# A change to a kernel

A Trainium2 kernel in Tile for eight cores. Each change is traced through the code before it is run; then its result is given, and at the end why.

## The inputs

From the reference program:

~~~python
kernel_name = 'mk_cond_seq_d2_seqx_r4_0ddc69'
~~~

The reference program's inputs, by name, type and shape, before any split over the cores:

~~~text
x: bfloat16 [4, 512, 256]
cond_1024: bfloat16 [4, 256]
L0_cond_ln1_w: bfloat16 [256]
L0_cond_ln1_b: bfloat16 [256]
L0_cond_ln2_w: bfloat16 [256]
L0_cond_ln2_b: bfloat16 [256]
L0_cond_wq: bfloat16 [256, 256]
L0_cond_bq: bfloat16 [256]
L0_cond_wk: bfloat16 [256, 256]
L0_cond_bk: bfloat16 [256]
L0_cond_wv: bfloat16 [256, 256]
L0_cond_bv: bfloat16 [256]
L0_cond_wo: bfloat16 [256, 256]
L0_cond_bo: bfloat16 [256]
L0_cond_wt_attn: bfloat16 [256, 512]
L0_cond_bt_attn: bfloat16 [512]
L0_cond_wt_ffn: bfloat16 [256, 512]
L0_cond_bt_ffn: bfloat16 [512]
L0_cond_w1: bfloat16 [256, 1024]
L0_cond_b1: bfloat16 [1024]
L0_cond_w2: bfloat16 [1024, 256]
L0_cond_b2: bfloat16 [256]
L1_cond_Wm: bfloat16 [256, 1536]
L1_cond_bm: bfloat16 [1536]
L1_cond_Lam_re: bfloat16 [64]
L1_cond_Lam_im: bfloat16 [64]
L1_cond_B_re: bfloat16 [64, 256]
L1_cond_B_im: bfloat16 [64, 256]
L1_cond_C_re: bfloat16 [256, 64]
L1_cond_C_im: bfloat16 [256, 64]
L1_cond_D_diag: bfloat16 [256]
L1_cond_log_step: bfloat16 [64]
L1_cond_Wc: bfloat16 [256, 512]
L1_cond_bc: bfloat16 [512]
L1_cond_W1: bfloat16 [256, 1024]
L1_cond_b1: bfloat16 [1024]
L1_cond_W2: bfloat16 [1024, 256]
L1_cond_b2: bfloat16 [256]
~~~

## The kernel

This version passes the check below.

~~~python
import contextlib
import ml_dtypes
import numpy as np
from concourse import bass, mybir
F32 = mybir.dt.float32
BF = mybir.dt.bfloat16
I32 = mybir.dt.int32
AF = mybir.ActivationFunctionType
ALU = mybir.AluOpType
AX = mybir.AxisListType
ENG = mybir.EngineType
EPS = 1e-5
MAGIC = 12582912.0
TWO_PI = float(2 * np.pi * (1 - 1e-6))
def input_shard_spec():
    return {
        "x": (("core_a", "core_b"), None, None),
        "cond_1024": (("core_a", "core_b"), None),
    }
def _consts():
    c = np.zeros((128, 450), np.float32)
    c[:, 0:128] = np.eye(128)
    for p in range(128):
        c[p, 128 + (p + 64) % 128] = 1.0
    c[0, 256:384] = 1.0
    for h in range(2):
        c[:, 384 + 32 * h:400 + 32 * h] = np.arange(1, 17)
        c[:, 400 + 32 * h:416 + 32 * h] = 16 * np.arange(16) + 256 * h
    c[0:64, 448] = 1.0
    c[64:, 448] = -1.0
    c[:, 449] = 1.0
    return c.astype(ml_dtypes.bfloat16)
def _selector():
    c = np.zeros((8, 2, 4, 128), np.float32)
    for r in range(8):
        c[r, r // 4, r % 4, :] = 1.0
    return c.reshape(8, 1024).astype(ml_dtypes.bfloat16)
def kernel(tc, ins, outs):
    nc = tc.nc
    out = outs[0]
    V, S, G, P = nc.vector, nc.scalar, nc.gpsimd, nc.tensor
    with contextlib.ExitStack() as es:
        sb = es.enter_context(tc.tile_pool(name="sb", bufs=1))
        wk2 = es.enter_context(tc.tile_pool(name="wk2", bufs=2))
        wk4 = es.enter_context(tc.tile_pool(name="wk4", bufs=4))
        PS = bass.MemoryType.PSUM
        psS = es.enter_context(tc.tile_pool(name="psS", bufs=4, space=PS))
        psT = es.enter_context(tc.tile_pool(name="psT", bufs=3, space=PS))
        psA = es.enter_context(tc.tile_pool(name="psA", bufs=1, space=PS))
        psM = psT
        wkp9 = es.enter_context(tc.tile_pool(name="wkp9", bufs=9))
        es.enter_context(tc.manual_schedule())
        def T(name, shape, dtype=F32):
            return sb.tile(shape, dtype, name=name)
        def wview(key):
            return ins[key][:, :].rearrange("(t p) n -> p t n", p=128)
        def rview(key, lo=0, n=None):
            r = ins[key][:] if n is None else ins[key][lo:lo + n]
            return r.rearrange("(o n) -> o n", o=1)
        def chunks(key, lo=0, n=None):
            r = ins[key][:] if n is None else ins[key][lo:lo + n]
            return r.rearrange("(t p) -> t p", p=128)
        cst = T("cst", [128, 450], BF)
        ident = cst[:, 0:128]
        swp = cst[:, 128:256]
        e0 = cst[:, 256:384]
        sg = cst[:, 448:449]
        RC1 = T("RC1", [128, 128], BF)
        RC2 = T("RC2", [128, 128], BF)
        BP = T("BP", [128, 1280], BF)
        SEL = T("SEL", [128, 2, 512], BF)
        BC = T("BC", [128, 2, 128], BF)
        wqp = T("wqp", [128, 2, 16, 32], BF)
        wkp = T("wkp", [128, 2, 16, 32], BF)
        V.memset(RC1[:], 0.0)
        V.memset(RC1[32:36, :].rearrange("p (j d) -> p j d", d=32)[:, :, 16:17], 1.0)
        V.memset(RC2[:], 0.0)
        ones1 = T("ones1", [1, 1], BF)
        V.memset(ones1[:], 1.0)
        mhalf = T("mhalf", [128, 2])
        V.memset(mhalf[:], -0.5)
        ebase = T("ebase", [128, 1])
        V.memset(ebase[:], float(np.e))
        hsel = T("hsel", [128, 2])
        V.memset(hsel[:, 0:1], 0.0)
        V.memset(hsel[:, 1:2], 1.0)
        V.memset(wqp[:], 0.0)
        V.memset(wkp[:], 0.0)
        V.memset(BP[:], 0.0)
        V.memset(BC[:], 0.0)
        G.memset(SEL[:], 0.0)
        x_sb = T("x_sb", [128, 4, 256], BF)
        cond_r = T("cond_r", [1, 256], BF)
        R3 = T("R3", [3, 64], BF)
        lam = T("lam", [128, 3])
        wta = T("wta", [128, 2, 512], BF)
        wk_s = T("wk_s", [128, 2, 256], BF)
        wq_s = T("wq_s", [128, 2, 256], BF)
        wv_s = T("wv_s", [128, 2, 256], BF)
        wo_s = T("wo_s", [128, 2, 256], BF)
        wtf = T("wtf", [128, 2, 512], BF)
        Wm_s = T("Wm_s", [128, 2, 1536], BF)
        Wc_s = T("Wc_s", [128, 2, 512], BF)
        w1_s = T("w1_s", [128, 2, 1024], BF)
        w2_s = T("w2_s", [128, 8, 256], BF)
        W1_s = T("W1_s", [128, 2, 1024], BF)
        W2_s = T("W2_s", [128, 8, 256], BF)
        Bst = T("Bst", [128, 256], BF)
        Cst = T("Cst", [128, 2, 3, 64], BF)
        B2_r = T("B2_r", [1, 256], BF)
        cdram = nc.inline_tensor(_consts(), name="cst_tab")
        sdram = nc.inline_tensor(_selector(), name="sel_tab")
        D = nc.sync.dma_start
        Dg = G.dma_start
        def padded(t):
            return t.rearrange("p (j d) -> p j d", d=32)[:, :, 0:16]
        D(out=x_sb[:], in_=ins["x"][0].rearrange("(t p) d -> p t d", p=128))
        S.dma_start(out=cond_r[:], in_=ins["cond_1024"][:, :])
        D(out=cst[:], in_=cdram[:, :])
        S.dma_start(out=wta[:], in_=wview("L0_cond_wt_attn"))
        Dg(out=RC1[64:68, :], in_=chunks("L0_cond_bt_attn"))
        Dg(out=RC1[68:70, :], in_=chunks("L0_cond_ln1_w"))
        Dg(out=RC1[70:72, :], in_=chunks("L0_cond_ln1_b"))
        D(out=wk_s[:], in_=wview("L0_cond_wk"))
        S.dma_start(out=wq_s[:], in_=wview("L0_cond_wq"))
        D(out=padded(RC1[0:4, :]), in_=ins["L0_cond_bq"][:].rearrange("(g j d) -> g j d", g=4, j=4))
        S.dma_start(out=padded(RC1[32:36, :]), in_=ins["L0_cond_bk"][:].rearrange("(g j d) -> g j d", g=4, j=4))
        for i, key in enumerate(("L1_cond_log_step", "L1_cond_Lam_im", "L1_cond_Lam_re")):
            D(out=R3[i:i + 1, :], in_=rview(key))
        D(out=wv_s[:], in_=wview("L0_cond_wv"))
        D(out=wtf[:], in_=wview("L0_cond_wt_ffn"))
        D(out=Wm_s[:], in_=wview("L1_cond_Wm"))
        D(out=Wc_s[:], in_=wview("L1_cond_Wc"))
        Dg(out=BP[0:1, 0:256], in_=rview("L0_cond_bv"))
        Dg(out=RC2[0:4, :], in_=chunks("L0_cond_bt_ffn"))
        Dg(out=RC2[4:14, :], in_=chunks("L1_cond_bm", 0, 1280))
        Dg(out=RC2[14:18, :], in_=chunks("L1_cond_bc"))
        D(out=RC2[18:20, :], in_=chunks("L0_cond_ln2_w"))
        D(out=RC2[20:22, :], in_=chunks("L0_cond_ln2_b"))
        D(out=RC2[22:24, :], in_=chunks("L1_cond_D_diag"))
        D(out=BP[0:1, 768:1024], in_=rview("L1_cond_bm", 1280, 256))
        D(out=W2_s[:], in_=wview("L1_cond_W2"))
        D(out=B2_r[:], in_=rview("L1_cond_b2"))
        D(out=Bst[0:64, :], in_=ins["L1_cond_B_re"][:, :])
        D(out=Bst[64:128, :], in_=ins["L1_cond_B_im"][:, :])
        D(out=Cst[:, :, 0, :], in_=wview("L1_cond_C_re"))
        D(out=Cst[:, :, 1, :], in_=wview("L1_cond_C_im"))
        D(out=wo_s[:], in_=wview("L0_cond_wo"))
        D(out=BP[0:1, 256:512], in_=rview("L0_cond_bo"))
        D(out=w1_s[:], in_=wview("L0_cond_w1"))
        D(out=BC[0:8, 0, :], in_=chunks("L0_cond_b1"))
        D(out=SEL[0:8, :, :].rearrange("p a b -> p (a b)"), in_=sdram[:, :])
        D(out=w2_s[:], in_=wview("L0_cond_w2"))
        D(out=BP[0:1, 512:768], in_=rview("L0_cond_b2"))
        D(out=W1_s[:], in_=wview("L1_cond_W1"))
        D(out=BC[0:8, 1, :], in_=chunks("L1_cond_b1"))
        half_v = V.partition_id() & 1
        half_g = G.partition_id() & 1
        half_pe = P.partition_id() & 1
        slot = V.partition_id() & 6
        hm = T("hm", [128, 1])
        Ms = T("Ms", [128, 8, 128], BF)
        G.memset(Ms[:], 0.0)
        Vau = T("Vau", [128, 4, 16, 17], BF)
        G.memset(Vau[:, :, :, 16:17], 1.0)
        S.preload_act_table_set("trig_and_small")
        rv = T("rv", [128, 8, 2])
        evs = [T(f"ev{q}", [128, 8, 256], BF) for q in range(2)]
        yo = [T(f"yo{q}", [128, 256], BF) for q in range(2)]
        cc = es.enter_context(tc.collective(replica_groups=[list(range(8))], shared_outs=[rv[:], evs[0][:], evs[1][:]], sems=3))
        def gts(o, a, s1, op0, s2=None, op1=None, eng=None):
            eng = eng or G
            if op1 is None:
                eng.tensor_scalar(out=o, in0=a, scalar1=s1, scalar2=None, op0=op0)
            else:
                eng.tensor_scalar(out=o, in0=a, scalar1=s1, scalar2=s2, op0=op0, op1=op1)
        def gtt(o, a, b, op, eng=None):
            (eng or G).tensor_tensor(out=o, in0=a, in1=b, op=op)
        mv1 = T("mv1", [128, 4, 2])
        rs1 = T("rs1", [128, 4])
        ve1 = T("ve1", [128, 4])
        xh = T("xh", [128, 4, 256], BF)
        tps = psT.tile([128, 8], F32, name="tps", tag="T")
        for c in range(2):
            P.matmul(tps[:, c:c + 1], cond_r[0:1, c * 128:(c + 1) * 128], ones1[:], start=True, stop=True)
        tT = T("tT", [128, 2], BF)
        S.copy(tT[:], tps[:, 0:2])
        for b in range(2):
            for t in (2 * b, 2 * b + 1):
                st = wk4.tile([128, 6], F32, name="st")
                V.bn_stats(out=st[:], in_=x_sb[:, t, :])
                V.bn_aggr(out=mv1[:, t, :], in_=st[:])
            gts(ve1[:, 2 * b:2 * b + 2], mv1[:, 2 * b:2 * b + 2, 1], EPS, ALU.add, eng=V)
            gtt(rs1[:, 2 * b:2 * b + 2], ve1[:, 2 * b:2 * b + 2], mhalf[:, 0:2], ALU.pow)
        c1p = psT.tile([128, 8], F32, name="c1p", tag="T")
        for i in range(4):
            for k in range(2):
                P.matmul(c1p[:, i:i + 1], wta[:, k, i * 128:(i + 1) * 128], tT[:, k:k + 1], start=(k == 0), stop=(k == 1))
        r1p = psT.tile([128, 128], BF, name="r1p", tag="T")
        P.transpose(r1p[:], RC1[:], ident)
        r1 = T("r1", [128, 72])
        S.copy(r1[:], r1p[:, 0:72])
        lmp = psA.tile([128, 4], F32, name="lmp", tag="A")
        for o in (0, 64):
            P.matmul(lmp[o:o + 64, 0:3], R3[:], cst[0:3, 0:3], start=True, stop=True)
        S.copy(lam[:], lmp[:, 0:3])
        md1 = T("md1", [128, 4])
        m1 = T("m1", [128, 4])
        tmp1 = T("tmp1", [128, 2])
        bq4 = T("bq4", [128, 4])
        bkc = r1[:, 32:36]
        V.tensor_tensor(out=md1[:], in0=c1p[:, 0:4], in1=r1[:, 64:68], op=ALU.add)
        V.tensor_copy(out=wkp[:, :, :, 0:16], in_=wk_s[:].rearrange("p t (h d) -> p t h d", d=16))
        V.scalar_tensor_tensor(out=m1[:, 0:2], in0=md1[:, 2:4], scalar=1.0, in1=r1[:, 68:70], op0=ALU.add, op1=ALU.mult)
        V.scalar_tensor_tensor(out=tmp1[:], in0=md1[:, 2:4], scalar=1.0, in1=r1[:, 70:72], op0=ALU.add, op1=ALU.mult)
        V.tensor_copy(out=wqp[:, :, :, 0:16], in_=wq_s[:].rearrange("p t (h d) -> p t h d", d=16))
        V.tensor_tensor(out=m1[:, 2:4], in0=tmp1[:], in1=md1[:, 0:2], op=ALU.add)
        dtc = T("dtc", [128, 1])
        th = T("th", [128, 1])
        ph = T("ph", [128, 2, 32])
        phr = T("phr", [128, 2, 32])
        E = T("E", [128, 2, 32])
        cs1 = E[:, :, 0]
        lr, li = lam[:, 2:3], lam[:, 1:2]
        lrc = T("lrc", [128, 1])
        it1 = T("it1", [128, 256])
        gtt(dtc[:], ebase[:], lam[:, 0:1], ALU.pow)
        gts(th[:], li, dtc[:], ALU.mult, float(1.0 / (2 * np.pi)), ALU.mult)
        gts(ph[:, 1, :], cst[:, bass.ds(half_g * 32 + 384, 32)], th[:], ALU.mult)
        gts(ph[:, 0, :], ph[:, 1, :], 0.25, ALU.add)
        gts(phr[:], ph[:], MAGIC, ALU.add, MAGIC, ALU.subtract)
        gtt(ph[:], ph[:], phr[:], ALU.subtract)
        gtt(lrc[:], lr, dtc[:], ALU.mult)
        gts(bq4[:], r1[:, 0:4], 0.25, ALU.mult)
        xnT = T("xnT", [128, 2, 512], BF)
        tps_ = []
        wrm = psT.tile([128, 512], F32, name="wrm", tag="T")
        for b in range(2):
            tp = psS.tile([128, 2, 256], BF, name=f"tp1_{b}", tag="S")
            if b == 0:
                for i in range(4):
                    P.matmul(wrm[:], cst[:, 0:128], x_sb[:, 2:4, :].rearrange("p a b -> p (a b)"), start=True, stop=True)
            for t in (2 * b, 2 * b + 1):
                V.tensor_scalar(out=xh[:, t, :], in0=x_sb[:, t, :], scalar1=mv1[:, t, 0:1], scalar2=rs1[:, t:t + 1],
                                op0=ALU.subtract, op1=ALU.mult)
                for d in range(2):
                    P.transpose(tp[:, d, (t % 2) * 128:(t % 2 + 1) * 128], xh[:, t, d * 128:(d + 1) * 128], ident)
            cs_ = slice(b * 256, b * 256 + 256)
            S.activation(xnT[:, 0, cs_], tp[:, 0, :], AF.Identity, scale=m1[:, 0:1], bias=m1[:, 2:3])
            tps_.append((tp, cs_))
        for tp, cs_ in tps_:
            V.tensor_scalar(out=xnT[:, 1, cs_], in0=tp[:, 1, :], scalar1=m1[:, 1:2], scalar2=m1[:, 3:4], op0=ALU.mult, op1=ALU.add)
        QT = T("QT", [128, 4, 256], BF)
        KA = T("KA", [128, 4, 512], BF)
        QA = T("QA", [128, 8, 128], BF)
        def proj(g, qeng):
            kp = psT.tile([128, 512], F32, name=f"kp{g}", tag="T")
            qp = psT.tile([128, 256], F32, name=f"qp{g}", tag="T")
            for k in range(2):
                P.matmul(kp[:], wkp[:, k, 4 * g:4 * g + 4, :].rearrange("p h d -> p (h d)"), xnT[:, k, :], start=(k == 0), stop=(k == 1))
            for k in range(2):
                P.matmul(qp[:], wqp[:, k, 4 * g:4 * g + 4, :].rearrange("p h d -> p (h d)"),
                         xnT[:, k, bass.ds(half_pe * 256, 256)], start=(k == 0), stop=(k == 1))
            S.activation(KA[:, g, :], kp[:], AF.Identity, bias=bkc[:, g:g + 1])
            if qeng is V:
                V.tensor_scalar(out=QT[:, g, :], in0=qp[:], scalar1=0.25, scalar2=bq4[:, g:g + 1], op0=ALU.mult, op1=ALU.add)
            else:
                S.activation(QT[:, g, :], qp[:], AF.Identity, scale=0.25, bias=bq4[:, g:g + 1])
        def vproj(tt):
            vp = psT.tile([128, 2, 256], F32, name=f"vp{tt}", tag="T")
            for i in range(2):
                t = 2 * tt + i
                P.matmul(vp[:, i, :], e0, BP[:, 0:256], start=True, stop=False)
                for k in range(2):
                    P.matmul(vp[:, i, :], xnT[:, k, t * 128:(t + 1) * 128], wv_s[:, k, :], start=False, stop=(k == 1))
            S.copy(Vau[:, 2 * tt:2 * tt + 2, :, 0:16], vp[:].rearrange("p t (h d) -> p t h d", d=16))
        def smm(u, js):
            qt, g = u // 4, u % 4
            for j in js:
                p = slice(32 * j, 32 * j + 32)
                s = psS.tile([128, 512], F32, name=f"s{u}_{j}", tag="S")
                P.matmul(s[:], QT[p, g, qt * 128:(qt + 1) * 128], KA[p, g, :], start=True, stop=True)
                sbank[(u, j)] = s
        def smax(u, js=range(4)):
            for j in js:
                V.tensor_reduce(out=Ms[:, u, 32 * j + 16:32 * j + 17], in_=sbank.pop((u, j))[:], axis=AX.X, op=ALU.max, negate=True)
        sbank = {}
        def aug(u, lo=0, hi=128, warm=2):
            qt, g = u // 4, u % 4
            qa = psT.tile([128, 512], F32, name=f"qa{u}_{lo}", tag="T")
            for i in range(warm):
                P.matmul(qa[:], ident, KA[:, g, :], start=True, stop=True)
            P.matmul(qa[:, 0:128], ident, QT[:, g, qt * 128:(qt + 1) * 128], start=True, stop=False)
            P.matmul(qa[:, 0:128], Ms[:, u, :], ident, start=False, stop=True)
            S.copy(QA[lo:hi, u, :], qa[lo:hi, 0:128])
        def scores(u, j0):
            g = u % 4
            Ts = [psT.tile([128, 4, 128], F32, name=f"T{u}_{j0 + i}", tag="T") for i in range(2)]
            for k in range(4):
                for i in range(2):
                    p = slice(32 * (j0 + i), 32 * (j0 + i) + 32)
                    P.matmul(Ts[i][:, k, :], KA[p, g, k * 128:(k + 1) * 128], QA[p, u, :], start=True, stop=True)
            for i in range(2):
                PT = wkp9.tile([128, 4, 128], BF, name="PT")
                S.activation(PT[:], Ts[i][:], AF.Exp)
                pts[(u, j0 + i)] = PT
        pts = {}
        def av(u, js):
            qt, g = u // 4, u % 4
            if A[qt] is None:
                A[qt] = psA.tile([128, 16, 17], F32, name=f"A{qt}", tag="A")
            for j in js:
                h = 4 * g + j
                PT = pts.pop((u, j))
                for k in range(4):
                    P.matmul(A[qt][:, h, :], PT[:, k, :], Vau[:, k, h, :], start=(k == 0), stop=(k == 3))
        A = [None, None]
        md = T("md", [128, 18])
        q1 = T("q1", [128, 18])
        m2 = T("m2", [128, 4])
        m4 = T("m4", [128, 4])
        diagG = T("diagG", [128, 2, 128], BF)
        diagD = T("diagD", [128, 2, 128], BF)
        CS = T("CS", [128, 2, 256])
        Crp = T("Crp", [128, 2, 256], BF)
        rc = T("rc", [128, 1])
        BT = T("BT", [128, 2, 256], BF)
        Wc1 = T("Wc1", [128, 256], BF)
        Wc2 = T("Wc2", [128, 256], BF)
        W2g = T("W2g", [128, 8, 256], BF)
        zl = T("zl", [128, 256])
        Pl = T("Pl", [128, 2, 256], BF)
        uT = T("uT", [128, 2, 256], BF)
        Y = [None, None]
        def ln_a(Yt):
            st = wk4.tile([128, 6], F32, name="st")
            V.bn_stats(out=st[:], in_=Yt[:])
            mv = wk4.tile([128, 2], F32, name="mv")
            V.bn_aggr(out=mv[:], in_=st[:])
            ve = wk4.tile([128, 1], F32, name="ve")
            gts(ve[:], mv[:, 1:2], EPS, ALU.add, eng=V)
            rs = wk4.tile([128, 1], F32, name="rs")
            gtt(rs[:], ve[:], mhalf[:, 0:1], ALU.pow)
            return mv, rs
        def ln_b(Yt, mr):
            xa = wk2.tile([128, 256], BF, name="xa")
            V.tensor_scalar(out=xa[:], in0=Yt[:], scalar1=mr[0][:, 0:1], scalar2=mr[1][:], op0=ALU.subtract, op1=ALU.mult)
            return xa
        def tr_mm(xa, name):
            tp = psS.tile([128, 2, 128], BF, name=name, tag="S")
            for d in range(2):
                P.transpose(tp[:, d, :], xa[:, d * 128:(d + 1) * 128], ident)
            return tp
        def tr_ev(tp, dst, scale, bias, act):
            for d in range(2):
                if act and d == 1:
                    S.activation(dst[:, d, :], tp[:, d, :], AF.Identity, scale=scale[:, d:d + 1], bias=bias[:, d:d + 1])
                else:
                    V.tensor_scalar(out=dst[:, d, :], in0=tp[:, d, :], scalar1=scale[:, d:d + 1], scalar2=bias[:, d:d + 1],
                                    op0=ALU.mult, op1=ALU.add)
        def ffn_pre(lay, q, name, warm=0):
            F = psT.tile([128, 4, 128], F32, name=f"{name}_{q}", tag="T")
            Ff = F[:].rearrange("p a b -> p (a b)")
            for i in range(warm):
                P.matmul(Ff, ident, KA[:, 0, :], start=True, stop=True)
            P.matmul(Ff, BC[:, lay, :], SEL[:, q, :], start=True, stop=True)
            return F
        def ffn_up(F, hn, w1, q):
            for i in range(4):
                f = 4 * q + i
                for k in range(2):
                    P.matmul(F[:, i, :], w1[:, k, f * 128:(f + 1) * 128], hn[:, k, :], start=False, stop=(k == 1), skip_group_check=True)
        def gelu(hT, F, q, func):
            S.activation(hT[:, q], F[:], func)
        def ffn_dn(hT, q, w2, bcol, Yt):
            if q == 0:
                P.matmul(Yt[:], e0, BP[:, bcol:bcol + 256], start=False, stop=False, skip_group_check=True)
            for i in range(4):
                f = 4 * q + i
                P.matmul(Yt[:], hT[:, q, i, :], w2[:, f, :], start=False, stop=(f == 7), skip_group_check=True)
        def y_init(qt):
            Y[qt] = psS.tile([128, 256], F32, name=f"Y{qt}", tag="S")
            P.matmul(Y[qt][:], ident, x_sb[:, bass.ds(half_pe * 2 + qt, 1), :].rearrange("p a b -> p (a b)"), start=True, stop=False)
            P.matmul(Y[qt][:], e0, BP[:, 256:512], start=False, stop=False)
        def ot_ev(tp, qt):
            oT = wk2.tile([128, 2, 128], BF, name="oT")
            V.tensor_copy(out=oT[:], in_=tp[:])
            for k in range(2):
                P.matmul(Y[qt][:], oT[:, k, :], wo_s[:, k, :], start=False, stop=(k == 1))
        def s5_up(qt):
            qs = slice(qt * 128, (qt + 1) * 128)
            up = psS.tile([128, 2, 128], F32, name=f"up{qt}", tag="S")
            for i in range(2):
                for k in range(2):
                    P.matmul(up[:, i, :], BT[:, k, i * 128:(i + 1) * 128], uT[:, k, qs], start=(k == 0), stop=(k == 1))
            return up
        def s5_rot(up, qt):
            qs = slice(qt * 128, (qt + 1) * 128)
            t12 = wk2.tile([128, 2, 128], F32, name="t12")
            V.tensor_tensor(out=t12[:], in0=up[:], in1=CS[:, :, qs], op=ALU.mult)
            return t12
        def s5_scan(t12, qt):
            qs = slice(qt * 128, (qt + 1) * 128)
            w = wk2.tile([128, 128], F32, name="w")
            V.tensor_tensor(out=w[:], in0=t12[:, 0, :], in1=t12[:, 1, :], op=ALU.add)
            V.tensor_tensor_scan(out=zl[:, qs], data0=rc[:].broadcast_to([128, 128]), data1=w[:],
                                 initial=(0.0 if qt == 0 else zl[:, 127:128]), op0=ALU.mult, op1=ALU.add)
        def s5_out(qt):
            qs = slice(qt * 128, (qt + 1) * 128)
            V.tensor_tensor(out=Pl[:, :, qs], in0=CS[:, :, qs],
                            in1=zl[:, qs].rearrange("p (o l) -> p o l", o=1).broadcast_to([128, 2, 128]), op=ALU.mult)
            Yt = Y[qt]
            for d in range(2):
                P.matmul(Yt[:, d * 128:(d + 1) * 128], uT[:, d, qs], diagD[:, d, :], start=False, stop=False, skip_group_check=True)
            P.matmul(Yt[:], Pl[:, 0, qs], Wc1[:], start=False, stop=False, skip_group_check=True)
            P.matmul(Yt[:], Pl[:, 1, qs], Wc2[:], start=False, stop=False, skip_group_check=True)
        def pre_exp():
            S.activation(rc[:], lrc[:], AF.Exp)
            rpow = T("rpow", [128, 256])
            S.activation(rpow[:], it1[:], AF.Exp, scale=lrc[:])
            return rpow
        def pre_cols():
            c2p = psM.tile([128, 18], F32, name="c2p", tag="T")
            def cv(i, W, c0):
                for k in range(2):
                    P.matmul(c2p[:, i:i + 1], W[:, k, c0:c0 + 128], tT[:, k:k + 1], start=(k == 0), stop=(k == 1))
            for i in range(4):
                cv(i, wtf, i * 128)
            for i in range(10):
                cv(4 + i, Wm_s, i * 128)
            for i in range(4):
                cv(14 + i, Wc_s, i * 128)
            c2r = T("c2r", [128, 18])
            S.copy(c2r[:], c2p[:])
            r2p = psM.tile([128, 128], BF, name="r2p", tag="T")
            P.transpose(r2p[:], RC2[:], ident)
            r2 = T("r2", [128, 24])
            S.copy(r2[:], r2p[:, 0:24])
            gtt(md[:], c2r[:], r2[:, 0:18], ALU.add)
            gts(q1[:], md[:], 1.0, ALU.add)
            gtt(m2[:, 0:2], q1[:, 2:4], r2[:, 18:20], ALU.mult)
            m2t = T("m2t", [128, 2])
            gtt(m2t[:], q1[:, 2:4], r2[:, 20:22], ALU.mult)
            gtt(m2[:, 2:4], m2t[:], md[:, 0:2], ALU.add)
            gtt(m4[:, 0:2], q1[:, 14:16], q1[:, 12:14], ALU.mult)
            m4t = T("m4t", [128, 2])
            gtt(m4t[:], q1[:, 12:14], md[:, 16:18], ALU.mult)
            gtt(m4[:, 2:4], m4t[:], md[:, 10:12], ALU.add)
            gD = T("gD", [128, 2])
            gtt(gD[:], md[:, 8:10], r2[:, 22:24], ALU.mult)
            gD_ref.append(gD)
        gD_ref = []
        def pre_diag():
            for d in range(2):
                gts(diagG[:, d, :], ident, md[:, 8 + d:9 + d], ALU.mult)
                gts(diagD[:, d, :], ident, gD_ref[0][:, d:d + 1], ALU.mult)
        def pre_tables(rpow):
            Ea = E[:, :, 16:32].rearrange("p c (a o) -> p c a o", o=1)
            Eb = E[:, :, 0:16].rearrange("p c (o b) -> p c o b", o=1)
            def ab(ca, cb):
                return Ea[:, ca].broadcast_to([128, 16, 16]), Eb[:, cb].broadcast_to([128, 16, 16])
            tq = T("tq", [128, 4, 256])
            for i, (ca, cb) in enumerate(((0, 0), (1, 1), (1, 0), (0, 1))):
                a, b = ab(ca, cb)
                gtt(tq[:, i, :].rearrange("p (a b) -> p a b", a=16), a, b, ALU.mult)
            gtt(CS[:, 0, :], tq[:, 0, :], tq[:, 1, :], ALU.subtract)
            gtt(CS[:, 1, :], tq[:, 2, :], tq[:, 3, :], ALU.add)
            rph = T("rph", [128, 256])
            gts(rph[:], rpow[:], hm[:], ALU.mult)
            for i in range(2):
                gtt(Crp[:, i, :], CS[:, i, :], rph[:], ALU.mult)
        def pre_B():
            nr = T("nr", [128, 2])
            gts(nr[:, 0:1], cs1[:, 0:1], rc[:], ALU.mult, -1.0, ALU.add)
            gts(nr[:, 1:2], cs1[:, 1:2], rc[:], ALU.mult)
            den = T("den", [128, 4])
            gtt(den[:, 0:1], lr, lr, ALU.mult)
            gtt(den[:, 1:2], li, li, ALU.mult)
            gtt(den[:, 2:3], den[:, 0:1], den[:, 1:2], ALU.add)
            rden = T("rden", [128, 1])
            V.reciprocal(out=rden[:], in_=den[:, 2:3])
            gg = T("gg", [128, 6])
            gtt(gg[:, 0:1], nr[:, 0:1], lr, ALU.mult)
            gtt(gg[:, 1:2], nr[:, 1:2], li, ALU.mult)
            gtt(gg[:, 0:1], gg[:, 0:1], gg[:, 1:2], ALU.add)
            gtt(gg[:, 2:3], nr[:, 1:2], lr, ALU.mult)
            gtt(gg[:, 3:4], nr[:, 0:1], li, ALU.mult)
            gtt(gg[:, 2:3], gg[:, 2:3], gg[:, 3:4], ALU.subtract)
            gre = T("gre", [128, 1])
            gim = T("gim", [128, 1])
            gtt(gre[:], gg[:, 0:1], rden[:], ALU.mult)
            gtt(gim[:], gg[:, 2:3], rden[:], ALU.mult)
            sgim = T("sgim", [128, 1])
            gtt(sgim[:], gim[:], sg, ALU.mult)
            ngre = T("ngre", [128, 1])
            gts(ngre[:], gre[:], sg, ALU.mult, -1.0, ALU.mult)
            Gb = T("Gb", [128, 256], BF)
            gt1 = T("gt1", [128, 4, 128])
            gts(gt1[:, 0, :], swp, sgim[:], ALU.mult)
            gts(gt1[:, 1, :], swp, ngre[:], ALU.mult)
            gts(gt1[:, 2, :], ident, gre[:], ALU.mult)
            gts(gt1[:, 3, :], ident, gim[:], ALU.mult)
            gtt(Gb[:].rearrange("p (a b) -> p a b", a=2), gt1[:, 0:2, :], gt1[:, 2:4, :], ALU.add)
            Gb_ref.append(Gb)
        Gb_ref = []
        def pre_B2():
            bp = psT.tile([128, 2, 256], F32, name="bp", tag="T")
            for d in range(2):
                P.matmul(bp[:, d, :], Bst[:, d * 128:(d + 1) * 128], Gb_ref[0][:], start=True, stop=True)
            V.tensor_copy(out=BT[:], in_=bp[:])
        def pre_C():
            sg2 = T("sg2", [128, 1])
            G.tensor_copy(out=Cst[:, :, 2, :], in_=Cst[:, :, 0, :])
            gts(sg2[:], sg, 2.0, ALU.mult)
            return sg2
        def pre_C2(sg2):
            wp = psT.tile([128, 2, 256], F32, name="wcp", tag="T")
            for i in range(2):
                for d in range(2):
                    P.matmul(wp[:, i, d * 128:(d + 1) * 128], Cst[:, d, i:i + 2, :].rearrange("p a b -> p (a b)"), diagG[:, d, :], start=True, stop=True)
            V.tensor_scalar(out=Wc1[:], in0=wp[:, 0, :], scalar1=sg2[:], scalar2=None, op0=ALU.mult)
            V.tensor_scalar(out=Wc2[:], in0=wp[:, 1, :], scalar1=-2.0, scalar2=None, op0=ALU.mult)
        def pre_gf():
            tTb = T("tTb", [128, 2, 128], BF)
            S.copy(tTb[:], tT[:].rearrange("p (k o) -> p k o", o=1).broadcast_to([128, 2, 128]))
            gfp = psT.tile([128, 256], F32, name="gfp", tag="T")
            P.matmul(gfp[:], e0, BP[:, 768:1024], start=True, stop=False)
            for k in range(2):
                P.matmul(gfp[:], tTb[:, k, :], Wm_s[:, k, 1280:1536], start=False, stop=(k == 1))
            gf = T("gf", [128, 256], BF)
            S.copy(gf[:], gfp[:])
            return gf
        def pre_W2(gf):
            for f in range(8):
                gtt(W2g[:, f, :], W2_s[:, f, :], gf[:], ALU.mult)
            gtt(BP[0:1, 1024:1280], B2_r[:], gf[0:1, :], ALU.mult)
        proj(0, V)
        S.activation(E[:], ph[:], AF.Sin, scale=TWO_PI)
        S.preload_act_table_set("exp_and_others")
        smm(0, (0, 1, 2, 3))
        smax(0)
        proj(1, S)
        vproj(0)
        vproj(1)
        G.iota(it1[:], pattern=[[1, 256]], base=1, channel_multiplier=0, allow_small_or_imprecise_dtypes=True)
        V.tensor_copy(out=hm[:], in_=hsel[:, bass.ds(half_v, 1)])
        smm(1, (0, 1))
        rpow = pre_exp()
        Asb = T("Asb", [128, 16, 17])
        rec0 = T("rec0", [128, 16])
        on0 = T("on0", [128, 16, 16], BF)
        for u in range(8):
            if u < 7:
                aug(u)
                smm(u + 1, (2, 3))
                smax(u + 1)
                scores(u, 0)
                if u < 2:
                    proj(u + 2, S)
                if u == 2:
                    pre_cols()
                    pre_B()
                if u == 3:
                    gf = pre_gf()
                    pre_tables(rpow)
                    pre_diag()
                    sg2 = pre_C()
                if u == 5:
                    S.copy(Asb[:], A[0][:])
                    V.reciprocal(out=rec0[:], in_=Asb[:, :, 16])
                    gtt(on0[:], Asb[:, :, 0:16], rec0[:].rearrange("p (h o) -> p h o", o=1).broadcast_to([128, 16, 16]), ALU.mult)
                    pre_W2(gf)
                scores(u, 2)
                if u < 6:
                    smm(u + 2, (0, 1))
                if u > 0:
                    if u == 5:
                        av(4, (0, 1))
                    av(u - 1, (2, 3))
                if u != 4:
                    av(u, (0, 1))
                if u == 6:
                    ot0 = psT.tile([128, 2, 128], BF, name="ot0", tag="T")
                    for d in range(2):
                        P.transpose(ot0[:, d, :], on0[:].rearrange("p h d -> p (h d)")[:, d * 128:(d + 1) * 128], ident)
            else:
                aug(u, 0, 64)
                scores(u, 0)
                av(6, (2, 3))
                aug(u, 64, 128, warm=1)
                scores(u, 2)
        y_init(0)
        ot_ev(ot0, 0)
        mr = ln_a(Y[0])
        av(7, (0, 1))
        pre_B2()
        x0 = ln_b(Y[0], mr)
        S.preload_act_table_set("gelu_and_others")
        hn0 = wk2.tile([128, 2, 128], BF, name="hn")
        tp = tr_mm(x0, "ha0")
        tr_ev(tp, hn0, m2[:, 0:2], m2[:, 2:4], False)
        av(7, (2, 3))
        rec1 = T("rec1", [128, 16])
        on1 = T("on1", [128, 16, 16], BF)
        V.reciprocal(out=rec1[:], in_=A[1][:, :, 16])
        V.tensor_tensor(out=on1[:], in0=A[1][:, :, 0:16], in1=rec1[:].rearrange("p (h o) -> p h o", o=1).broadcast_to([128, 16, 16]), op=ALU.mult)
        F0 = [ffn_pre(0, 0, "fa0"), None]
        ffn_up(F0[0], hn0, w1_s, 0)
        hT0 = wk2.tile([128, 2, 4, 128], BF, name="hT")
        gelu(hT0, F0[0], 0, AF.Gelu)
        y_init(1)
        ot1 = tr_mm(on1[:].rearrange("p h d -> p (h d)"), "ot1")
        F0[1] = ffn_pre(0, 1, "fa0")
        ffn_up(F0[1], hn0, w1_s, 1)
        gelu(hT0, F0[1], 1, AF.Gelu)
        ot_ev(ot1, 1)
        mr1 = ln_a(Y[1])
        ffn_dn(hT0, 0, w2_s, 512, Y[0])
        ffn_dn(hT0, 1, w2_s, 512, Y[0])
        x1 = ln_b(Y[1], mr1)
        F1 = [ffn_pre(0, q, "fa1", 2 * q) for q in range(2)]
        hn1 = wk2.tile([128, 2, 128], BF, name="hn")
        tp = tr_mm(x1, "ha1")
        tr_ev(tp, hn1, m2[:, 0:2], m2[:, 2:4], True)
        mr0 = ln_a(Y[0])
        hT1 = wk2.tile([128, 2, 4, 128], BF, name="hT")
        for q in range(2):
            ffn_up(F1[q], hn1, w1_s, q)
            gelu(hT1, F1[q], q, AF.Gelu)
        xb0 = ln_b(Y[0], mr0)
        tp = tr_mm(xb0, "ub0")
        tr_ev(tp, uT[:, :, 0:128], q1[:, 6:8], md[:, 4:6], False)
        up0 = s5_up(0)
        ffn_dn(hT1, 0, w2_s, 512, Y[1])
        ffn_dn(hT1, 1, w2_s, 512, Y[1])
        t12 = s5_rot(up0, 0)
        mr1 = ln_a(Y[1])
        s5_scan(t12, 0)
        xb1 = ln_b(Y[1], mr1)
        tp = tr_mm(xb1, "ub1")
        tr_ev(tp, uT[:, :, 128:256], q1[:, 6:8], md[:, 4:6], True)
        S.preload_act_table_set("gelu_apprx_tanh_and_others")
        up1 = s5_up(1)
        pre_C2(sg2)
        t12 = s5_rot(up1, 1)
        s5_scan(t12, 1)
        zin = T("zin", [128, 1])
        Pc = T("Pc", [128, 2, 256], BF)
        cc.remote_dma_broadcast_einops(rv[:], zl[:, 254:256], remote_sem=cc.sems[0], repeat="R p f -> S p R f")
        for qt in range(2):
            s5_out(qt)
        cc.wait_inc(cc.sems[0], 16, acquire=[rv[:]])
        V.tensor_copy(out=zin[:], in_=rv[:, bass.ds(slot, 1), 1:2].rearrange("p a b -> p (a b)"))
        for qt in range(2):
            qs = slice(qt * 128, (qt + 1) * 128)
            V.tensor_scalar(out=Pc[:, :, qs], in0=Crp[:, :, qs], scalar1=zin[:], scalar2=None, op0=ALU.mult)
        mrs = []
        for qt in range(2):
            qs = slice(qt * 128, (qt + 1) * 128)
            P.matmul(Y[qt][:], Pc[:, 0, qs], Wc1[:], start=False, stop=False, skip_group_check=True)
            P.matmul(Y[qt][:], Pc[:, 1, qs], Wc2[:], start=False, stop=True, skip_group_check=True)
            mrs.append(ln_a(Y[qt]))
        F = [[None, None], [None, None]]
        hT = [wk2.tile([128, 2, 4, 128], BF, name="hT") for _ in range(2)]
        F[0] = [ffn_pre(1, q, "fc0", 2) for q in range(2)]
        hns, xcs = [], []
        for qt in range(2):
            xcs.append(ln_b(Y[qt], mrs[qt]))
            hns.append(wk2.tile([128, 2, 128], BF, name="hn"))
        tp = tr_mm(xcs[0], "hc0")
        tr_ev(tp, hns[0], m4[:, 0:2], m4[:, 2:4], True)
        ffn_up(F[0][0], hns[0], W1_s, 0)
        tp = tr_mm(xcs[1], "hc1")
        tr_ev(tp, hns[1], m4[:, 0:2], m4[:, 2:4], True)
        gelu(hT[0], F[0][0], 0, AF.Gelu_apprx_tanh)
        ffn_up(F[0][1], hns[0], W1_s, 1)
        gelu(hT[0], F[0][1], 1, AF.Gelu_apprx_tanh)
        F[1][0] = ffn_pre(1, 0, "fc1")
        ffn_up(F[1][0], hns[1], W1_s, 0)
        gelu(hT[1], F[1][0], 0, AF.Gelu_apprx_tanh)
        F[1][1] = ffn_pre(1, 1, "fc1")
        ffn_dn(hT[0], 0, W2g, 1024, Y[0])
        ffn_dn(hT[0], 1, W2g, 1024, Y[0])
        ffn_up(F[1][1], hns[1], W1_s, 1)
        gelu(hT[1], F[1][1], 1, AF.Gelu_apprx_tanh)
        ffn_dn(hT[1], 0, W2g, 1024, Y[1])
        ffn_dn(hT[1], 1, W2g, 1024, Y[1])
        of = out[:, :, :].rearrange("b l d -> (b l) d").rearrange("(r t p) d -> p t r d", r=8, t=2)
        for qt in range(2):
            V.tensor_copy(out=yo[qt][:], in_=Y[qt][:])
            cc.remote_dma_broadcast_einops(evs[qt][:], yo[qt][:], remote_sem=cc.sems[1 + qt], repeat="R p f -> S p R f")
        for qt in range(2):
            cc.wait_inc(cc.sems[1 + qt], 16, acquire=[evs[qt][:]])
            nc.sync.dma_start(out=of[:, qt, :, :], in_=evs[qt][:])
~~~

## The check

Each version is built for the chip and then run in the instruction-level simulator with its race detector on. The run must end, and the outputs must be finite and agree with the reference within bounds. A version can fail by a data race, a semaphore race, a deadlock, NaN or inf, wrong values, a read of memory that it has not written, or a refusal by the build. The simulator fills memory that was never written with NaN and refuses most reads of bytes that still belong to an earlier tile. Tile gives a tile its slot at its first write; tiles of one tag take their slots in the order in which the code first writes them, while other ready work may be reordered; a deadlock over slots is found when the kernel is built.

## Change 1, to the kernel above

~~~diff
--- before.py
+++ after.py
@@ -131,10 +131,6 @@
         D(out=wtf[:], in_=wview("L0_cond_wt_ffn"))
         D(out=Wm_s[:], in_=wview("L1_cond_Wm"))
         D(out=Wc_s[:], in_=wview("L1_cond_Wc"))
-        Dg(out=BP[0:1, 0:256], in_=rview("L0_cond_bv"))
-        Dg(out=RC2[0:4, :], in_=chunks("L0_cond_bt_ffn"))
-        Dg(out=RC2[4:14, :], in_=chunks("L1_cond_bm", 0, 1280))
-        Dg(out=RC2[14:18, :], in_=chunks("L1_cond_bc"))
         D(out=RC2[18:20, :], in_=chunks("L0_cond_ln2_w"))
         D(out=RC2[20:22, :], in_=chunks("L0_cond_ln2_b"))
         D(out=RC2[22:24, :], in_=chunks("L1_cond_D_diag"))
@@ -160,10 +156,7 @@
         slot = V.partition_id() & 6
         hm = T("hm", [128, 1])
         Ms = T("Ms", [128, 8, 128], BF)
-        G.memset(Ms[:], 0.0)
         Vau = T("Vau", [128, 4, 16, 17], BF)
-        G.memset(Vau[:, :, :, 16:17], 1.0)
-        S.preload_act_table_set("trig_and_small")
         rv = T("rv", [128, 8, 2])
         evs = [T(f"ev{q}", [128, 8, 256], BF) for q in range(2)]
         yo = [T(f"yo{q}", [128, 256], BF) for q in range(2)]
@@ -185,6 +178,11 @@
             P.matmul(tps[:, c:c + 1], cond_r[0:1, c * 128:(c + 1) * 128], ones1[:], start=True, stop=True)
         tT = T("tT", [128, 2], BF)
         S.copy(tT[:], tps[:, 0:2])
+        wrm = psS.tile([128, 512], F32, name="wrm", tag="S")
+        def warmup(n):
+            for _ in range(n):
+                P.matmul(wrm[:], x_sb[:, 0, 0:128], x_sb[:, 2:4, :].rearrange("p a b -> p (a b)"), start=True, stop=True)
+        warmup(3)
         for b in range(2):
             for t in (2 * b, 2 * b + 1):
                 st = wk4.tile([128, 6], F32, name="st")
@@ -204,6 +202,7 @@
         for o in (0, 64):
             P.matmul(lmp[o:o + 64, 0:3], R3[:], cst[0:3, 0:3], start=True, stop=True)
         S.copy(lam[:], lmp[:, 0:3])
+        S.preload_act_table_set("trig_and_small")
         md1 = T("md1", [128, 4])
         m1 = T("m1", [128, 4])
         tmp1 = T("tmp1", [128, 2])
@@ -224,22 +223,26 @@
         lr, li = lam[:, 2:3], lam[:, 1:2]
         lrc = T("lrc", [128, 1])
         it1 = T("it1", [128, 256])
+        gts(bq4[:], r1[:, 0:4], 0.25, ALU.mult)
         gtt(dtc[:], ebase[:], lam[:, 0:1], ALU.pow)
         gts(th[:], li, dtc[:], ALU.mult, float(1.0 / (2 * np.pi)), ALU.mult)
         gts(ph[:, 1, :], cst[:, bass.ds(half_g * 32 + 384, 32)], th[:], ALU.mult)
         gts(ph[:, 0, :], ph[:, 1, :], 0.25, ALU.add)
         gts(phr[:], ph[:], MAGIC, ALU.add, MAGIC, ALU.subtract)
         gtt(ph[:], ph[:], phr[:], ALU.subtract)
+        G.memset(Ms[:], 0.0)
+        G.memset(Vau[:, :, :, 16:17], 1.0)
+        Dg(out=BP[0:1, 0:256], in_=rview("L0_cond_bv"))
+        Dg(out=RC2[0:4, :], in_=chunks("L0_cond_bt_ffn"))
+        Dg(out=RC2[4:14, :], in_=chunks("L1_cond_bm", 0, 1280))
+        Dg(out=RC2[14:18, :], in_=chunks("L1_cond_bc"))
         gtt(lrc[:], lr, dtc[:], ALU.mult)
-        gts(bq4[:], r1[:, 0:4], 0.25, ALU.mult)
         xnT = T("xnT", [128, 2, 512], BF)
         tps_ = []
-        wrm = psT.tile([128, 512], F32, name="wrm", tag="T")
         for b in range(2):
             tp = psS.tile([128, 2, 256], BF, name=f"tp1_{b}", tag="S")
             if b == 0:
-                for i in range(4):
-                    P.matmul(wrm[:], cst[:, 0:128], x_sb[:, 2:4, :].rearrange("p a b -> p (a b)"), start=True, stop=True)
+                warmup(3)
             for t in (2 * b, 2 * b + 1):
                 V.tensor_scalar(out=xh[:, t, :], in0=x_sb[:, t, :], scalar1=mv1[:, t, 0:1], scalar2=rs1[:, t:t + 1],
                                 op0=ALU.subtract, op1=ALU.mult)
@@ -253,19 +256,20 @@
         QT = T("QT", [128, 4, 256], BF)
         KA = T("KA", [128, 4, 512], BF)
         QA = T("QA", [128, 8, 128], BF)
-        def proj(g, qeng):
+        kps, qps = {}, {}
+        def proj(g, qtag):
             kp = psT.tile([128, 512], F32, name=f"kp{g}", tag="T")
-            qp = psT.tile([128, 256], F32, name=f"qp{g}", tag="T")
+            qp = (psA if qtag == "A" else psT).tile([128, 256], F32, name=f"qp{g}", tag=qtag)
             for k in range(2):
                 P.matmul(kp[:], wkp[:, k, 4 * g:4 * g + 4, :].rearrange("p h d -> p (h d)"), xnT[:, k, :], start=(k == 0), stop=(k == 1))
             for k in range(2):
                 P.matmul(qp[:], wqp[:, k, 4 * g:4 * g + 4, :].rearrange("p h d -> p (h d)"),
                          xnT[:, k, bass.ds(half_pe * 256, 256)], start=(k == 0), stop=(k == 1))
-            S.activation(KA[:, g, :], kp[:], AF.Identity, bias=bkc[:, g:g + 1])
-            if qeng is V:
-                V.tensor_scalar(out=QT[:, g, :], in0=qp[:], scalar1=0.25, scalar2=bq4[:, g:g + 1], op0=ALU.mult, op1=ALU.add)
-            else:
-                S.activation(QT[:, g, :], qp[:], AF.Identity, scale=0.25, bias=bq4[:, g:g + 1])
+            kps[g], qps[g] = kp, qp
+        def k_ev(g):
+            S.activation(KA[:, g, :], kps[g][:], AF.Identity, bias=bkc[:, g:g + 1])
+        def q_ev(g):
+            V.tensor_scalar(out=QT[:, g, :], in0=qps[g][:], scalar1=0.25, scalar2=bq4[:, g:g + 1], op0=ALU.mult, op1=ALU.add)
         def vproj(tt):
             vp = psT.tile([128, 2, 256], F32, name=f"vp{tt}", tag="T")
             for i in range(2):
@@ -285,25 +289,30 @@
             for j in js:
                 V.tensor_reduce(out=Ms[:, u, 32 * j + 16:32 * j + 17], in_=sbank.pop((u, j))[:], axis=AX.X, op=ALU.max, negate=True)
         sbank = {}
-        def aug(u, lo=0, hi=128, warm=2):
+        def aug(u, lo=0, hi=128):
             qt, g = u // 4, u % 4
-            qa = psT.tile([128, 512], F32, name=f"qa{u}_{lo}", tag="T")
-            for i in range(warm):
-                P.matmul(qa[:], ident, KA[:, g, :], start=True, stop=True)
-            P.matmul(qa[:, 0:128], ident, QT[:, g, qt * 128:(qt + 1) * 128], start=True, stop=False)
-            P.matmul(qa[:, 0:128], Ms[:, u, :], ident, start=False, stop=True)
-            S.copy(QA[lo:hi, u, :], qa[lo:hi, 0:128])
-        def scores(u, j0):
+            qa = psT.tile([128, 128], F32, name=f"qa{u}_{lo}", tag="T")
+            P.matmul(qa[:], ident, QT[:, g, qt * 128:(qt + 1) * 128], start=True, stop=False)
+            P.matmul(qa[:], Ms[:, u, :], ident, start=False, stop=True)
+            S.copy(QA[lo:hi, u, :], qa[lo:hi, :])
+        tt_ = {}
+        def sc_alloc(u, js):
+            for j in js:
+                tt_[(u, j)] = psT.tile([128, 4, 128], F32, name=f"T{u}_{j}", tag="T")
+        def sc_warm(u, j, n):
+            for _ in range(n):
+                P.matmul(tt_[(u, j)][:].rearrange("p a b -> p (a b)"), ident, KA[:, u % 4, :], start=True, stop=True)
+        def sc_mm(u, js):
             g = u % 4
-            Ts = [psT.tile([128, 4, 128], F32, name=f"T{u}_{j0 + i}", tag="T") for i in range(2)]
             for k in range(4):
-                for i in range(2):
-                    p = slice(32 * (j0 + i), 32 * (j0 + i) + 32)
-                    P.matmul(Ts[i][:, k, :], KA[p, g, k * 128:(k + 1) * 128], QA[p, u, :], start=True, stop=True)
-            for i in range(2):
+                for j in js:
+                    p = slice(32 * j, 32 * j + 32)
+                    P.matmul(tt_[(u, j)][:, k, :], KA[p, g, k * 128:(k + 1) * 128], QA[p, u, :], start=True, stop=True)
+        def sc_exp(u, js):
+            for j in js:
                 PT = wkp9.tile([128, 4, 128], BF, name="PT")
-                S.activation(PT[:], Ts[i][:], AF.Exp)
-                pts[(u, j0 + i)] = PT
+                S.activation(PT[:], tt_.pop((u, j))[:], AF.Exp)
+                pts[(u, j)] = PT
         pts = {}
         def av(u, js):
             qt, g = u // 4, u % 4
@@ -534,61 +543,90 @@
             for f in range(8):
                 gtt(W2g[:, f, :], W2_s[:, f, :], gf[:], ALU.mult)
             gtt(BP[0:1, 1024:1280], B2_r[:], gf[0:1, :], ALU.mult)
-        proj(0, V)
+        proj(0, "T")
+        k_ev(0)
+        q_ev(0)
         S.activation(E[:], ph[:], AF.Sin, scale=TWO_PI)
         S.preload_act_table_set("exp_and_others")
         smm(0, (0, 1, 2, 3))
-        smax(0)
-        proj(1, S)
+        proj(1, "A")
+        smax(0, (0, 1))
+        q_ev(1)
+        smax(0, (2, 3))
+        k_ev(1)
         vproj(0)
         vproj(1)
+        proj(2, "A")
         G.iota(it1[:], pattern=[[1, 256]], base=1, channel_multiplier=0, allow_small_or_imprecise_dtypes=True)
         V.tensor_copy(out=hm[:], in_=hsel[:, bass.ds(half_v, 1)])
-        smm(1, (0, 1))
-        rpow = pre_exp()
+        smm(1, (0, 1, 2))
         Asb = T("Asb", [128, 16, 17])
         rec0 = T("rec0", [128, 16])
         on0 = T("on0", [128, 16, 16], BF)
         for u in range(8):
             if u < 7:
                 aug(u)
-                smm(u + 1, (2, 3))
-                smax(u + 1)
-                scores(u, 0)
+                sc_alloc(u, (0, 1))
+                sc_warm(u, 0, 2)
+                smm(u + 1, (3,))
                 if u < 2:
-                    proj(u + 2, S)
-                if u == 2:
-                    pre_cols()
-                    pre_B()
-                if u == 3:
-                    gf = pre_gf()
-                    pre_tables(rpow)
-                    pre_diag()
-                    sg2 = pre_C()
+                    smax(u + 1, (0,))
+                    q_ev(u + 2)
+                    smax(u + 1, (1, 2, 3))
+                else:
+                    smax(u + 1)
+                sc_mm(u, (0, 1))
+                sc_exp(u, (0,))
+                if u == 0:
+                    k_ev(2)
+                sc_exp(u, (1,))
+                sc_alloc(u, (2,))
+                sc_mm(u, (2,))
+                sc_exp(u, (2,))
+                if u < 6:
+                    smm(u + 2, (0, 1))
+                sc_alloc(u, (3,))
+                sc_mm(u, (3,))
                 if u == 5:
                     S.copy(Asb[:], A[0][:])
                     V.reciprocal(out=rec0[:], in_=Asb[:, :, 16])
                     gtt(on0[:], Asb[:, :, 0:16], rec0[:].rearrange("p (h o) -> p h o", o=1).broadcast_to([128, 16, 16]), ALU.mult)
                     pre_W2(gf)
-                scores(u, 2)
+                sc_exp(u, (3,))
                 if u < 6:
-                    smm(u + 2, (0, 1))
+                    smm(u + 2, (2,))
                 if u > 0:
                     if u == 5:
                         av(4, (0, 1))
                     av(u - 1, (2, 3))
                 if u != 4:
                     av(u, (0, 1))
+                if u == 0:
+                    proj(3, "T")
+                    k_ev(3)
+                if u == 1:
+                    rpow = pre_exp()
+                    pre_cols()
+                    pre_B()
+                if u == 2:
+                    gf = pre_gf()
+                    pre_tables(rpow)
+                    pre_diag()
+                    sg2 = pre_C()
                 if u == 6:
                     ot0 = psT.tile([128, 2, 128], BF, name="ot0", tag="T")
                     for d in range(2):
                         P.transpose(ot0[:, d, :], on0[:].rearrange("p h d -> p (h d)")[:, d * 128:(d + 1) * 128], ident)
             else:
                 aug(u, 0, 64)
-                scores(u, 0)
+                sc_alloc(u, (0, 1))
+                sc_mm(u, (0, 1))
+                sc_exp(u, (0, 1))
                 av(6, (2, 3))
-                aug(u, 64, 128, warm=1)
-                scores(u, 2)
+                aug(u, 64, 128)
+                sc_alloc(u, (2, 3))
+                sc_mm(u, (2, 3))
+                sc_exp(u, (2, 3))
         y_init(0)
         ot_ev(ot0, 0)
         mr = ln_a(Y[0])
~~~

### Trace

1. Hunks in order.
 - Four `Dg` loads (`BP[0:1, 0:256]`, `RC2[0:4]`, `RC2[4:14]`, `RC2[14:18]`) leave the DMA block.
 - `G.memset(Ms)`, the `Vau` ones memset and the `trig_and_small` preload leave their place.
 - `wrm` becomes a psS tile, tag "S", with `warmup(3)` early.
 - The preload returns after the `lam` copy.
 - `bq4` moves up; the memsets and four loads return after the `ph` chain; a second `warmup(3)` replaces four matmuls.
 - `proj` is split into `proj`, `k_ev`, `q_ev`, with `qp` in "A" or "T".
 - `aug` loses its warm matmuls; `scores` splits into `sc_alloc`, `sc_warm`, `sc_mm`, `sc_exp`.
 - The u loop is reordered, with pre blocks one trip earlier within it and `pre_exp` moved into it.

2. Moved loads and memsets: does a reader come first? `BP[:, 0:256]` is first read in `vproj(0)`, which follows. `RC2` is first read by `P.transpose(r2p[:], RC2[:], ident)` inside `pre_cols`, now at the end of u=1. `V.memset(BP[:], 0.0)` and `V.memset(RC2[:], 0.0)` still precede the loads. `Ms` is first written by `smax(0, (0, 1))` and read by `aug(0)`; the G memset precedes both in code. `Vau` column 16 is first read by `av(0, ...)`. All tracked dependencies; every byte is written first.

3. Preload. `S.copy(tT)`, `S.copy(r1)` and `S.copy(lam)` now run before any explicit preload. The Trainium skill says copy is in every set, and that a back-end pass loads a table before an activation needing one. `AF.Sin` on `E` still follows the trig preload and precedes the exp one. `pre_exp` now runs at u=1, under the exp set. Closed.

4. `bq4` on G reads `r1`, an SBUF tile copied from `r1p` earlier. GpSimd touches no PSUM there. `q_ev` on V takes one PSUM tensor `qps[g]` and a [128,1] pointer in SBUF: legal.

5. Tag "S", four banks. `wrm` is written first, and its last writer is the second `warmup(3)`. It is never read, and its operands `x_sb[:, 0, 0:128]` and `x_sb[:, 2:4, :]` are loaded; widths are 128 and 512, one bank. Then `tp1_0` and `tp1_1` take two more. `s0_0..s0_3` need `wrm` and the `tp1` tiles released: their readers all precede in code. `smm(1, (0, 1, 2))` follows both `smax(0, ...)` calls. At u=0 `smm(1, (3,))` makes four live: s1_0..s1_3. `smm(2, (0, 1))` follows all of `smax(1, ...)`, then `smm(2, (2,))`. At u=3 the same: s4_0..2 live, s4_3 joins, then s5_0..2 after `smax(4)`. At u=6 only `smm(7, (3,))` runs, and `smax(7)` drains it. `y_init(0)` finds free banks. No cycle.

6. Tag "A", one bank. Order of first writes: lmp, qp1, qp2, A0, A1. Does any release lie behind the next writer? `S.copy(lam)` frees lmp; `q_ev(1)` precedes `proj(2, "A")`; `q_ev(2)` comes at u=0 before `av(0, (0, 1))`. `S.copy(Asb[:], A[0][:])` at u=5 precedes `av(4, (0, 1))`, the first writer of A1; A0's last writer is `av(3, (2, 3))` at u=4. `q_ev(2)` on V stands behind `smax(1, (0,))`, whose scores are already issued on the tensor queue. Closed.

7. Tag "T", three banks, with `kp2` held into u=0. Before the loop: kp2 waits for kp1, freed by `k_ev(1)`. At u=0: kp2, qa0, then T0_0 at `sc_warm`. T0_1 is first written in `sc_mm(0, (0, 1))`. Would it need kp2's bank? `k_ev(2)` stands after `sc_exp(0, (0,))`, which needs all four k slices of T0_0, and those interleave with T0_1. If slots went strictly round the ring, that would be a cycle. But qa0 is free once `S.copy(QA...)`, earlier in code, has run, and slots come from a free pool. The unchanged code depends on this too: Y0 stays in "S" while later tiles come and go. T0_1 takes qa0's bank.

8. Rest of u=0: T0_2 follows exp 0, `k_ev(2)` and exp 1; T0_3 likewise. `proj(3, "T")` takes kp3 and qp3; three earlier T tiles are already read. `k_ev(3)` frees kp3; qp3 lives into u=1. There: qp3, qa1, T1_0, with T1_1 taking qa1's bank; `q_ev(3)` is on V after `smax(2, (0,))`, whose operand was issued at u=0. The end of u=1 needs c2p and r2p, then u=2 gfp; each predecessor has its reader ahead. At u=6 ot0 is written and lives past the loop. At u=7: ot0, qa7_0, T7_0; T7_1 takes qa7_0's bank; qa7_64 waits for exps already issued; T7_2 and T7_3 fit. No deadlock.

9. Data for g=2 and g=3. `smm(2, (0, 1))` at u=0 needs `KA[2]` (after `k_ev(2)`) and `QT[2]` (after `q_ev(2)`): both earlier. `smm(3, (0, 1))` at u=1 needs `k_ev(3)` from u=0 and `q_ev(3)` earlier in u=1. Closed. The Q arithmetic stays 0.25·q + `bq4`.

10. `sc_warm` writes all 512 columns of T(u,0) with a full-array product, and `sc_mm` overwrites each 128-column slice with `start=True`. No warm value survives into `sc_exp`. Could the full-array write and the row tile collide in one bank? The Trainium skill's hazard is different row tiles of one mode at once; here the full array uses the very row group that the j=0 tile needs, and the skill says matmuls start and complete in program order. `smm(u + 1, (3,))` between them goes to another bank. Each T bank sees only one j. Its sole reader comes after.

11. `aug` without warm: `qa` is [128,128], first matmul `start=True`, second accumulates over the same region. At u=7 it writes `QA[0:64]`, later `QA[64:128]`, matching j 0,1 and 2,3.

12. `wkp9`, nine buffers: entering u, two PTs remain, four are added, six live. u=4 skips `av(4, (0, 1))`, so four remain; u=5 adds four, eight live, below nine. `pts` keys are set before each pop.

13. Pre blocks. `pre_exp` (u=1) reads `lrc` and `it1`, both written. `pre_B` reads `rc`, written just before. `pre_gf`, `pre_tables(rpow)` and `pre_diag` at u=2 follow `pre_cols`, which fills `md` and `gD_ref`. `pre_W2(gf)` at u=5 has `gf`. `sg2` exists for `pre_C2`. No name is used before definition, and no `warm` argument reaches `aug`.

14. Weighing: no fault found. The riskiest new access is T0_1's first write while kp2 is still held; `S.copy(QA[lo:hi, u, :], qa[lo:hi, :])`, earlier in code, frees a bank for it. Second is the mix of full-array and row-tile writes in one bank, closed by the shared row group and in-order matmuls. The forecast is a pass.

Verdict before the run: it passes the check (chance of passing: 85 in 100).

### Result

The version passed the check.

## Why change 1 passed

A near version read memory that it had not written, or went out of bounds:

~~~text
concourse.bass_interp.WorkerFailure: Worker process crashed during simulation: 1 (exit code 1), 2 (exit code 1), 3 (exit code 1), 4 (exit code 1), 5 (exit code 1), 6 (exit code 1), 7 (exit code 1), 8 (exit code 1)
Worker 1 raised RuntimeError: Attempt to read data for sbuf tensor rc_328 (id: 78) accessed memory that's uninitialized
(The other workers' errors are in this exception's `raised`, and on stderr.)
~~~

From that version to this one:

~~~diff
--- before.py
+++ after.py
@@ -606,9 +606,9 @@
                     k_ev(3)
                 if u == 1:
+                    rpow = pre_exp()
                     pre_cols()
                     pre_B()
                 if u == 2:
                     gf = pre_gf()
-                    rpow = pre_exp()
                     pre_tables(rpow)
                     pre_diag()
~~~

The easiest place to break is `pre_B`, which now runs at the end of u=1. Its lines `gts(nr[:, 0:1], cs1[:, 0:1], rc[:], ALU.mult, -1.0, ALU.add)` and the next one read `rc`. The only writer of `rc` before that is `S.activation(rc[:], lrc[:], AF.Exp)` in `pre_exp`.

In the kernel before the change, `rpow = pre_exp()` stood before the u loop, so any later `pre_B` was covered. The change takes that line into the loop, so its trip and place now matter. Here it stands under `if u == 1:` ahead of `pre_B()`, so a recorded write precedes the read and Tile can order the GpSimd operand behind the ScalarE write.

The near version called `pre_exp()` at u == 2, after `pre_B` at u == 1. The read had no earlier write to depend on, and the message names it: `rc_328`, "uninitialized". The message gives no instruction, but the only other reader of `rc` in the code is `s5_scan`, which is called after the loop, so the reader is one of those two `nr` lines. The rule is the checker's, for reads such as these two: memory that was not written may not be read.

The other tight place is `T0_1` while `kp2` is held. `S.copy(QA[lo:hi, u, :], qa[lo:hi, :])`, earlier in code, frees a bank for it, and Tile takes slots from a free pool.

The trace in hindsight. Step 13 decided it: "`pre_B` reads `rc`, written just before" is the order the near version broke. Step 7's doubt over `kp2` and `T0_1` is settled by the build: no cycle over slots.

Step 10 has one false statement, "Each T bank sees only one j": tag "T" has three banks and every trip writes four score tiles, so banks are reused by other j. Only each tile holds one j, and `sc_exp` reads it before its bank passes on. Step 2 also calls `smax(0, (0, 1))` the first writer of `Ms`; the first is `G.memset(Ms[:], 0.0)`, as the rest of its sentence implies, and its conclusion stands.

The pass does not settle on the chip step 10's full-array and row-tile writes into one bank; that is not run. No step rested on left-out lines.

To carry over. When helper calls are moved between trips of an unrolled loop, list the tiles each helper reads and check that the helper writing each one, here `pre_exp` for `rc`, is still called earlier in the code.
